# A change to a kernel

A Trainium2 kernel in Tile for eight cores. Each change is traced through the code before it is run; then its result is given, and at the end why.

## The inputs

From the reference program:

~~~python
kernel_name = 'mk_decoder_preln_d1_seqx_r8_5a46d4'
~~~

The reference program's inputs, by name, type and shape, before any split over the cores:

~~~text
x: bfloat16 [32, 128, 128]
ctx_1024: bfloat16 [32, 128, 128]
L0_attn_W_attn: bfloat16 [384, 128]
L0_attn_b_attn: bfloat16 [384]
L0_attn_W_proj: bfloat16 [128, 128]
L0_attn_b_proj: bfloat16 [128]
L0_xattn_Wk: bfloat16 [128, 128]
L0_xattn_Wv: bfloat16 [128, 128]
L0_xattn_bv: bfloat16 [128]
L0_xattn_Wq: bfloat16 [128, 128]
L0_xattn_bq: bfloat16 [128]
L0_xattn_Wo: bfloat16 [128, 128]
L0_xattn_bo: bfloat16 [128]
L0_ffn_router_w: bfloat16 [8, 128]
L0_ffn_w_gate: bfloat16 [8, 128, 256]
L0_ffn_w_up: bfloat16 [8, 128, 256]
L0_ffn_w_down: bfloat16 [8, 256, 128]
L0_ffn_sw_gate: bfloat16 [128, 256]
L0_ffn_sw_up: bfloat16 [128, 256]
L0_ffn_sw_down: bfloat16 [256, 128]
L0_ffn_gate_w: bfloat16 [1, 128]
~~~

## The kernel

This version passes the check below. Lines that stand in the diff are not repeated here, as marked.

~~~python
import numpy as np
import ml_dtypes
from contextlib import ExitStack
import concourse.bass as bass
import concourse.tile as tile
# ... lines 6 to 19 stand in the diff
def _consts():
    d2 = np.arange(0, HD // 2, dtype=np.float32)
    theta = (1.0 / 10000.0 ** (2.0 * d2 / HD)).astype(np.float32)
# ... lines 23 to 49 stand in the diff
        W = es.enter_context(tc.tile_pool(name="work", bufs=2))
        PT = es.enter_context(tc.tile_pool(name="ptile", bufs=3))
        PB = es.enter_context(tc.psum_pool(name="ps_big", bufs=2))
        PM = es.enter_context(tc.psum_pool(name="ps_m", bufs=3))
        PA = es.enter_context(tc.psum_pool(name="ps_acc", bufs=1))
        def load(eng, shape, dt, src, name):
# ... lines 56 to 69 stand in the diff
        wqx = P.tile([128, C + 1], BF, name="wqx")
        nc.sync.dma_start(out=wqx[:, 0:C], in_=ins["L0_xattn_Wq"][:])
        nc.sync.dma_start(out=wqx[:, C:C + 1], in_=ins["L0_xattn_bq"][:].unsqueeze(1))
        wkx = load(nc.sync, [128, C], BF, ins["L0_xattn_Wk"][:], "wkx")
        wvx = load(nc.sync, [128, C], BF, ins["L0_xattn_Wv"][:], "wvx")
        wox = load(nc.sync, [128, C], BF, ins["L0_xattn_Wo"][:], "wox")
        bvx = load(nc.sync, [128, 1], BF, ins["L0_xattn_bv"][:].unsqueeze(1), "bvx")
        borow = load(nc.sync, [1, C], BF, ins["L0_xattn_bo"][:].unsqueeze(0), "borow")
# ... lines 78 to 84 stand in the diff
        nc.sync.dma_start(out=wg[:, 0:8, :], in_=ins["L0_ffn_w_gate"][:].rearrange("e d f -> d e f"))
        nc.sync.dma_start(out=wg[:, 8, :], in_=ins["L0_ffn_sw_gate"][:])
        nc.sync.dma_start(out=wu[:, 0:8, :], in_=ins["L0_ffn_w_up"][:].rearrange("e d f -> d e f"))
# ... lines 88 to 315 stand in the diff
~~~

## The check

Each version is built for the chip and then run in the instruction-level simulator with its race detector on. The run must end, and the outputs must be finite and agree with the reference within bounds. A version can fail by a data race, a semaphore race, a deadlock, NaN or inf, wrong values, a read of memory that it has not written, or a refusal by the build. The simulator fills memory that was never written with NaN and refuses most reads of bytes that still belong to an earlier tile. Tile gives a tile its slot at its first write; tiles of one tag take their slots in the order in which the code first writes them, while other ready work may be reordered; a deadlock over slots is found when the kernel is built. The race detector takes semaphore waits and drains, with what follows from them, as order. Queue order serves between TensorE's matmuls and transposes, except in the row-tile case below; on another engine it does not order a compute instruction's write after an earlier compute instruction's read, whatever the distance. It also counts as data races, when nothing orders them, two engines on one PSUM bank and 32-partition quadrant, reads included; two matmuls from different row tiles of one tiling mode into one bank and quadrant; and two Pool instructions in which different Q7 cores both read or both write the same 16 partitions, the cores being counted from each operand's start partition. A wait on an engine's compute instruction covers its earlier compute instructions. Most reads of SBUF or PSUM bytes last written under another tensor's name are refused, padding included.

## Change 1, to the kernel above

~~~diff
--- before.py
+++ after.py
@@ -6,14 +6,19 @@
 from concourse import mybir
 from concourse.kernels.custom_comms.mesh import tile_mesh_allgather_device
 F32 = mybir.dt.float32
+I32 = mybir.dt.int32
 BF = mybir.dt.bfloat16
 FH = mybir.dt.float16
 ALU = mybir.AluOpType
 ACT = mybir.ActivationFunctionType
 AX = mybir.AxisListType
+ENG = mybir.EngineType
 B, T, C, NH, HD, E, F = 4, 128, 128, 16, 8, 8, 256
 G, GB = 2, 2
 GT = GB * T
+SC1 = float(1.0 / np.sqrt(HD))
+SC2 = float(1.0 / np.sqrt(C))
+DEN_LO, DEN_HI = 1e-28, 1e30
 def input_shard_spec():
     s = (("core_a", "core_b", "hbm"), None, None)
     return {"x": s, "ctx_1024": s}
@@ -23,27 +28,24 @@
     ang = np.einsum("n,d->nd", np.arange(1, T + 1, dtype=np.float32), theta)
     ang = np.concatenate([ang, ang], axis=-1)
     f = (np.cos(ang) + np.sin(ang)).astype(np.float32)
-    frep = np.tile(f.T, (NH, 1))
-    hm = np.zeros((128, 4), np.float32)
+    frep = np.tile(f.T, (NH, 1)).astype(np.float32)
+    perm = np.arange(T).reshape(T // 2, 2).T.reshape(-1)
+    fq = np.zeros((128, 4, T), np.float32)
     for c in range(128):
-        hm[c, (c % 32) // 8] = 1.0
-    eps = np.full((128, 1), 1e-5, np.float32)
-    cf = np.concatenate([frep, hm, eps], axis=1).astype(np.float32)
-    ident = np.eye(128, dtype=np.float32)
-    tri = (np.arange(128)[:, None] <= np.arange(128)[None, :]).astype(np.float32)
-    cb = np.concatenate([ident, tri], axis=1).astype(ml_dtypes.bfloat16)
-    sel = np.zeros((9, 9, 128), np.float32)
-    for e in range(9):
-        sel[e, e, :] = 1.0
-    return cf, cb, ident.astype(np.float16), sel.reshape(9, -1).astype(np.float16)
+        fq[c, (c % 32) // 8] = frep[c, perm]
+    cf = np.concatenate([frep, fq.reshape(128, -1)], axis=1).astype(np.float32)
+    tri = (np.arange(T)[:, None] <= perm[None, :]).astype(np.float32)
+    pm = (np.arange(T)[:, None] == perm[None, :]).astype(np.float32)
+    cb = np.concatenate([pm, tri], axis=1).astype(ml_dtypes.bfloat16)
+    sh = np.roll(np.eye(128, dtype=np.float32), 64, axis=1).astype(np.float16)
+    return cf, cb, sh
 def kernel(tc: tile.TileContext, ins: dict, outs: list) -> None:
     nc = tc.nc
     out = outs[0]
-    cf_np, cb_np, ih_np, sel_np = _consts()
+    cf_np, cb_np, sh_np = _consts()
     cf_d = nc.inline_tensor(cf_np, name="const_f32")
     cb_d = nc.inline_tensor(cb_np, name="const_bf16")
-    ih_d = nc.inline_tensor(ih_np, name="const_idh")
-    sel_d = nc.inline_tensor(sel_np, name="const_sel")
+    sh_d = nc.inline_tensor(sh_np, name="const_shift")
     V, S, PE, GP = nc.vector, nc.scalar, nc.tensor, nc.gpsimd
     with ExitStack() as es:
         P = es.enter_context(tc.tile_pool(name="persist", bufs=1))
@@ -56,14 +58,29 @@
             t = P.tile(shape, dt, name=name)
             eng.dma_start(out=t[:], in_=src)
             return t
+        ones = P.tile([128, 128], BF, name="ones")
+        GP.memset(ones[:], 1.0)
+        ih = P.tile([128, 128], FH, name="ih")
+        ib = P.tile([128, 128], BF, name="ib")
+        for dst in (ib, ih):
+            GP.affine_select(out=dst[:], in_=ones[:], pattern=[[-1, 128]], compare_op=ALU.is_equal, fill=0.0,
+                             base=0, channel_multiplier=1)
+        eps = P.tile([128, 1], F32, name="eps")
+        V.memset(eps[:], 1e-5)
+        vaug = P.tile([128, B, NH, HD + 1], FH, name="vaug")
+        V.memset(vaug[:], 1.0)
+        v2 = P.tile([128, B, C + 1], BF, name="v2")
+        V.memset(v2[:], 1.0)
+        onesb = ones
+        xv = ins["x"][:].rearrange("b t d -> t b d")
+        x_sb = P.tile([128, B, C], BF, name="x_sb")
+        nc.sync.dma_start(out=x_sb[:, 0:2, :], in_=xv[:, 0:2, :])
+        wat = load(nc.scalar, [128, 3, C], BF, ins["L0_attn_W_attn"][:].rearrange("(g c) d -> c g d", g=3), "wat")
         S.preload_act_table_set("natural_log_exp_and_others")
-        xv = ins["x"][:].rearrange("b t d -> t b d")
-        x_sb = [load(nc.sync, [128, GB, C], BF, xv[:, g * GB:(g + 1) * GB, :], f"x{g}") for g in range(G)]
-        ih = load(nc.scalar, [128, C], FH, ih_d[:, :], "ih")
-        wat = load(nc.scalar, [128, 3, C], BF, ins["L0_attn_W_attn"][:].rearrange("(g c) d -> c g d", g=3), "wat")
-        cb = load(nc.sync, [128, 2 * C], BF, cb_d[:, :], "cb")
+        nc.sync.dma_start(out=x_sb[:, 2:4, :], in_=xv[:, 2:4, :])
+        cf = load(nc.scalar, [128, 5 * T], F32, cf_d[:, :], "cf")
         batt = load(nc.sync, [128, 3], BF, ins["L0_attn_b_attn"][:].rearrange("(g c) -> c g", g=3), "batt")
-        cf = load(nc.sync, [128, cf_np.shape[1]], F32, cf_d[:, :], "cf")
+        cb = load(nc.scalar, [128, 2 * C], BF, cb_d[:, :], "cb")
         wpr = load(nc.sync, [128, C], BF, ins["L0_attn_W_proj"][:], "wpr")
         bprow = load(nc.sync, [1, C], BF, ins["L0_attn_b_proj"][:].unsqueeze(0), "bprow")
         ctx_sb = load(nc.sync, [128, B, C], BF, ins["ctx_1024"][:].rearrange("b t d -> t b d"), "ctx_sb")
@@ -78,7 +95,6 @@
         rw = P.tile([9, C], BF, name="rw")
         nc.sync.dma_start(out=rw[0:8, :], in_=ins["L0_ffn_router_w"][:])
         nc.sync.dma_start(out=rw[8:9, :], in_=ins["L0_ffn_gate_w"][:])
-        sel = load(nc.sync, [9, 9 * 128], FH, sel_d[:, :], "sel")
         wg = P.tile([128, 9, F], BF, name="wg")
         wu = P.tile([128, 9, F], BF, name="wu")
         wd = P.tile([128, 9, 2, C], BF, name="wd")
@@ -88,228 +104,288 @@
         nc.sync.dma_start(out=wu[:, 8, :], in_=ins["L0_ffn_sw_up"][:])
         nc.sync.dma_start(out=wd[:, 0:8, :, :], in_=ins["L0_ffn_w_down"][:].rearrange("e (k p) d -> p e k d", p=128))
         nc.sync.dma_start(out=wd[:, 8, :, :], in_=ins["L0_ffn_sw_down"][:].rearrange("(k p) d -> p k d", p=128))
-        ib, tri = cb[:, 0:128], cb[:, 128:256]
-        frep, hm, eps = cf[:, 0:128], cf[:, 128:132], cf[:, 132:133]
-        onesb = P.tile([1, 512], BF, name="onesb")
-        GP.memset(onesb[:], 1.0)
-        vaug = P.tile([128, B, NH, HD + 1], FH, name="vaug")
-        GP.memset(vaug[:], 1.0)
-        v2 = P.tile([128, B, C + 1], BF, name="v2")
-        GP.memset(v2[:], 1.0)
-        def layernorm_T(srcs, g, tag, evac):
-            st = W.tile([128, GB, 6], F32, name="st", tag="st" + tag)
-            mv = W.tile([128, GB, 2], F32, name="mv", tag="mv" + tag)
-            rs = W.tile([128, GB], F32, name="rs", tag="rs" + tag)
-            for b in range(GB):
-                V.bn_stats(out=st[:, b, :], in_=srcs[b])
-                V.bn_aggr(out=mv[:, b, :], in_=st[:, b, :])
-            S.activation(out=rs[:], in_=mv[:, :, 1], func=ACT.Ln, bias=eps)
-            S.activation(out=rs[:], in_=rs[:], func=ACT.Exp, scale=-0.5)
-            xn = W.tile([128, GB, C], FH, name="xn", tag="xn" + tag)
-            tp = PM.tile([128, GB, T], FH, name="tp", tag="m")
-            for b in range(GB):
-                V.tensor_scalar(out=xn[:, b, :], in0=srcs[b], scalar1=mv[:, b, 0:1], scalar2=rs[:, b:b + 1],
-                                op0=ALU.subtract, op1=ALU.mult)
-                PE.transpose(tp[:, b, :], xn[:, b, :], ih[:])
-            xT = P.tile([128, GB, T], FH, name="xT" + tag + str(g))
-            evac(out=xT[:], in_=tp[:])
-            return xT
-        wT_ps = PM.tile([128, 4, C], BF, name="wT_ps", tag="m")
+        shf = load(nc.sync, [128, C], FH, sh_d[:, :], "shf")
+        frep, fq = cf[:, 0:T], cf[:, T:5 * T].rearrange("c (h t) -> c h t", h=4)
+        pmat, tri = cb[:, 0:128], cb[:, 128:256]
+        def norm(src, tag, dst):
+            st = W.tile([128, 6], F32, name="st", tag="st")
+            mv = W.tile([128, 2], F32, name="mv", tag="mv")
+            rs = W.tile([128, 1], F32, name="rs", tag="rs")
+            V.bn_stats(out=st[:], in_=src)
+            V.bn_aggr(out=mv[:], in_=st[:])
+            S.activation(out=rs[:], in_=mv[:, 1:2], func=ACT.Ln, bias=eps[:])
+            r = S.activation(out=rs[:], in_=rs[:], func=ACT.Exp, scale=-0.5)
+            V.tensor_scalar(out=dst, in0=src, scalar1=mv[:, 0:1], scalar2=rs[:], op0=ALU.subtract, op1=ALU.mult)
+            return r
+        def transp(dst, src, ev):
+            tp = PM.tile([128, T], FH, name="tp", tag="m")
+            PE.transpose(tp[:], src, ih[:])
+            ev(out=dst, in_=tp[:])
+        wT_ps = PM.tile([128, 3, C], BF, name="wT_ps", tag="m")
         wT = P.tile([128, 4, C], BF, name="wT")
         for i in range(3):
-            PE.transpose(wT_ps[:, i, :], wat[:, i, :], ib)
-        PE.transpose(wT_ps[:, 3, :], wpr[:], ib)
-        S.copy(out=wT[:], in_=wT_ps[:])
+            PE.transpose(wT_ps[:, i, :], wat[:, i, :], ib[:])
+        S.copy(out=wT[:, 0:3, :], in_=wT_ps[:])
         qm, kT = [], []
-        for g in range(G):
-            xT = layernorm_T([x_sb[g][:, b, :] for b in range(GB)], g, "a", V.tensor_copy)
-            ps = PM.tile([128, 2, GB, T], F32, name="qk_ps", tag="m")
-            for i in range(2):
-                PE.matmul(ps[:, i], lhsT=wT[:, i, :], rhs=xT[:], start=True, stop=True)
-            vps = PM.tile([128, GB, C], F32, name="vps", tag="m")
-            for b in range(GB):
-                PE.matmul(vps[:, b, :], lhsT=xT[:, b, :], rhs=wT[:, 2, :], start=True, stop=True)
-            qT = W.tile([128, GB, T], FH, name="qT", tag="qT")
-            kt = P.tile([128, GB, T], FH, name=f"kT{g}")
-            for i, dst in ((0, qT), (1, kt)):
-                V.scalar_tensor_tensor(out=dst[:], in0=ps[:, i], scalar=batt[:, i:i + 1],
-                                       in1=frep.unsqueeze(1).to_broadcast([128, GB, T]), op0=ALU.add, op1=ALU.mult)
-            q4 = P.tile([128, 4, GB, T], FH, name=f"qm{g}")
-            for h in range(4):
-                if h % 2 == 0:
-                    V.tensor_scalar(out=q4[:, h], in0=qT[:], scalar1=hm[:, h:h + 1], scalar2=None, op0=ALU.mult)
-                else:
-                    GP.tensor_scalar(out=q4[:, h], in0=qT[:], scalar1=hm[:, h:h + 1], scalar2=None, op0=ALU.mult)
-            S.copy(out=vaug[:, g * GB:(g + 1) * GB, :, 0:HD], in_=vps[:].rearrange("k b (h d) -> k b h d", h=NH))
+        def qkv(b):
+            xn = W.tile([128, C], FH, name="xn1", tag="xn1")
+            norm(x_sb[:, b, :], "a", xn[:])
+            xT = W.tile([128, T], FH, name="xT1", tag="xT1")
+            transp(xT[:], xn[:], V.tensor_copy)
+            ps = PM.tile([128, 3, T], F32, name="qkv_ps", tag="m")
+            PE.matmul(ps[:, 1], lhsT=wT[:, 1, :], rhs=xT[:], start=True, stop=True)
+            PE.matmul(ps[:, 0], lhsT=wT[:, 0, :], rhs=xT[:].rearrange("c (p j) -> c j p", j=2), start=True, stop=True)
+            PE.matmul(ps[:, 2], lhsT=xT[:], rhs=wT[:, 2, :], start=True, stop=True)
+            kt = P.tile([128, T], FH, name=f"kT{b}")
+            q4 = P.tile([128, 4, T], FH, name=f"qm{b}")
+            V.scalar_tensor_tensor(out=kt[:], in0=ps[:, 1], scalar=batt[:, 1:2], in1=frep, op0=ALU.add, op1=ALU.mult)
+            V.scalar_tensor_tensor(out=q4[:], in0=ps[:, 0].unsqueeze(1).to_broadcast([128, 4, T]), scalar=batt[:, 0:1], in1=fq,
+                                   op0=ALU.add, op1=ALU.mult)
+            S.copy(out=vaug[:, b, :, 0:HD], in_=ps[:, 2].rearrange("k (h d) -> k h d", h=NH))
             qm.append(q4)
             kT.append(kt)
-        ypss = []
-        for g in range(G):
-            yps = PA.tile([128, GB, NH, 16], F32, name="yps", tag="y")
-            ypss.append(yps)
+        def attn(b, yv):
+            for half in range(2):
+                sps = PB.tile([128, 2, 512], F32, name="sps", tag="big")
+                for jj in range(2):
+                    j = half * 2 + jj
+                    PE.matmul(sps[:, jj, :], lhsT=kT[b][32 * j:32 * j + 32, :], rhs=qm[b][32 * j:32 * j + 32, :, :], start=True, stop=True)
+                pt = PT.tile([128, 8, T], BF, name="pt", tag="pt")
+                S.activation(out=pt[:], in_=sps[:], func=ACT.Exp, scale=SC1)
+                pm = PT.tile([128, 8, T], BF, name="pm", tag="pm")
+                if half == 0:
+                    GP.affine_select(out=pm[:].rearrange("k h (j p) -> k h j p", j=2), in_=pt[:].rearrange("k h (j p) -> k h j p", j=2),
+                                     pattern=[[0, 8], [1, 2], [2, T // 2]], compare_op=ALU.is_ge, fill=0.0, base=0, channel_multiplier=-1)
+                else:
+                    V.tensor_tensor(out=pm[:], in0=pt[:], in1=tri.unsqueeze(1).to_broadcast([128, 8, T]), op=ALU.mult)
+                for hh in range(8):
+                    h = half * 8 + hh
+                    PE.matmul(yv[:, h, 0:HD + 1], lhsT=pm[:, hh, :], rhs=vaug[:, b, h, :], start=True, stop=True)
+        def attn_exact(b, yv):
+            tps = PM.tile([128, T], BF, name="tps", tag="m")
+            PE.transpose(tps[:], tri, ib[:])
+            neg = W.tile([128, T], F32, name="neg", tag="neg")
+            V.tensor_scalar(out=neg[:], in0=tps[:], scalar1=-1.0, scalar2=1e30, op0=ALU.add, op1=ALU.mult)
+            for half in range(2):
+                sps = PB.tile([128, 2, 4, T], F32, name="spx", tag="big")
+                for jj in range(2):
+                    j = half * 2 + jj
+                    for h in range(4):
+                        PE.matmul(sps[:, jj, h, :], lhsT=qm[b][32 * j:32 * j + 32, h, :], rhs=kT[b][32 * j:32 * j + 32, :], start=True, stop=True)
+                sm = W.tile([128, 8, T], F32, name="sm", tag="sm", bufs=1)
+                V.tensor_tensor(out=sm[:], in0=sps[:].rearrange("q j h k -> q (j h) k"), in1=neg[:].unsqueeze(1).to_broadcast([128, 8, T]), op=ALU.add)
+                mxx = W.tile([128, 8], F32, name="mxx", tag="mxx")
+                V.tensor_reduce(out=mxx[:], in_=sm[:], axis=AX.X, op=ALU.max)
+                V.tensor_tensor(out=sm[:], in0=sm[:], in1=mxx[:].unsqueeze(2).to_broadcast([128, 8, T]), op=ALU.subtract)
+                pt = PT.tile([128, 8, T], BF, name="ptx", tag="pt")
+                S.activation(out=pt[:], in_=sm[:], func=ACT.Exp, scale=SC1)
+                tpx = PM.tile([128, 8, T], BF, name="tpx", tag="m")
+                for hh in range(8):
+                    PE.transpose(tpx[:, hh, :], pt[:, hh, :], ib[:])
+                pm = PT.tile([128, 8, T], BF, name="pmx", tag="pm")
+                V.tensor_copy(out=pm[:], in_=tpx[:])
+                for hh in range(8):
+                    h = half * 8 + hh
+                    PE.matmul(yv[:, h, 0:HD + 1], lhsT=pm[:, hh, :], rhs=vaug[:, b, h, :], start=True, stop=True)
+        cc = {}
+        def proj_prep():
+            wps = PM.tile([128, 2, C], BF, name="wps", tag="m")
+            PE.transpose(wps[:, 0, :], wpr[:], ib[:])
+            V.tensor_copy(out=wT[:, 3, :], in_=wps[:, 0, :])
+            bps = PM.tile([1, 512], F32, name="bps", tag="m")
+            PE.matmul(bps[:, 0:C], lhsT=batt[:, 2:3], rhs=wT[:, 3, :], start=True, stop=False)
+            PE.matmul(bps[:, 0:C], lhsT=onesb[0:1, 0:1], rhs=bprow[:], start=False, stop=True)
+            bp4 = P.tile([1, C], BF, name="bp4")
+            V.tensor_copy(out=bp4[:], in_=bps[:, 0:C])
+            cc["bp4"] = bp4
+        def ctx_prep():
+            ctp = PM.tile([128, B + 1, T], BF, name="ctp", tag="m")
+            for b in range(B):
+                PE.transpose(ctp[:, b, :], ctx_sb[:, b, :], ib[:])
+            PE.transpose(ctp[:, B, :], wox[:], ib[:])
+            ctxT = P.tile([128, B + 1, T], BF, name="ctxT")
+            V.tensor_copy(out=ctxT[:], in_=ctp[:])
+            woT = ctxT[:, B, :]
+            mps = PM.tile([128, 512], F32, name="mps", tag="m")
+            PE.matmul(mps[:, 0:C + 1], lhsT=wkx[:], rhs=wqx[:], start=True, stop=True)
+            PE.matmul(mps[:, C + 1:2 * C + 1], lhsT=wvx[:], rhs=woT, start=True, stop=True)
+            mb = P.tile([128, 2 * C + 1], BF, name="mb")
+            V.tensor_copy(out=mb[:], in_=mps[:, 0:2 * C + 1])
+            b2s = PM.tile([1, 512], F32, name="b2s", tag="m")
+            PE.matmul(b2s[:, 0:C], lhsT=bvx[:], rhs=woT, start=True, stop=False)
+            PE.matmul(b2s[:, 0:C], lhsT=onesb[0:1, 0:1], rhs=borow[:], start=False, stop=True)
+            bo4 = P.tile([1, B, C], BF, name="bo4")
+            V.tensor_copy(out=bo4[:], in_=b2s[:, 0:C].unsqueeze(1).to_broadcast([1, B, C]))
+            kps = PM.tile([128, B, T], F32, name="kps", tag="m")
+            PE.matmul(kps[:], lhsT=mb[:, 0:C], rhs=ctxT[:, 0:B, :], start=True, stop=True)
+            kpT = P.tile([128, B, T], FH, name="kpT")
+            V.tensor_copy(out=kpT[:], in_=kps[:])
+            v2ps = PM.tile([128, B, C], F32, name="v2ps", tag="m")
+            for b in range(B):
+                PE.matmul(v2ps[:, b, :], lhsT=ctxT[:, b, :], rhs=mb[:, C + 1:2 * C + 1], start=(b == 0), stop=False, skip_group_check=True)
+            PE.matmul(v2ps[:], lhsT=onesb[0:1, 0:T], rhs=bo4[:], start=False, stop=True, skip_group_check=True)
+            V.tensor_copy(out=v2[:, :, 0:C], in_=v2ps[:])
+            bkps = PM.tile([128, 512], F32, name="bkps", tag="m")
+            for b in range(B):
+                PE.matmul(bkps[:, b:b + 1], lhsT=ctxT[:, b, :], rhs=mb[:, C:C + 1], start=True, stop=True)
+            bk = P.tile([128, B], F32, name="bk")
+            V.tensor_scalar(out=bk[:], in0=bkps[:, 0:B], scalar1=SC2, scalar2=None, op0=ALU.mult)
+            rwp = PM.tile([128, 16], BF, name="rwp", tag="m")
+            PE.transpose(rwp[:, 0:9], rw[:], ib[0:9, 0:9])
+            rwT = P.tile([128, 9], BF, name="rwT")
+            V.tensor_copy(out=rwT[:], in_=rwp[:, 0:9])
+            cc.update(ctxT=ctxT, mb=mb, kpT=kpT, bk=bk, rwT=rwT)
+        x2 = [P.tile([128, C], F32, name=f"x2_{b}") for b in range(B)]
+        x2h = [P.tile([128, C], FH, name=f"x2h_{b}") for b in range(B)]
+        xn3 = [P.tile([128, C], FH, name=f"xn3_{b}") for b in range(B)]
+        n3T = [P.tile([128, GB, T], FH, name=f"n3T_{g}") for g in range(G)]
+        D = [P.tile([128, 9, T], FH, name=f"D_{b}") for b in range(B)]
+        dens = [P.tile([128, GB, NH + 1], F32, name=f"dens_{g}") for g in range(G)]
+        last_exp = [None]
+        def chain(b, yv, exact=False):
+            g, gb = b // GB, b % GB
+            y = W.tile([128, NH, HD], FH, name="y", tag="y")
+            den = W.tile([128, NH], F32, name="den", tag="den") if exact else dens[g][:, gb, 0:NH]
+            V.tensor_copy(out=den[:], in_=yv[:, :, HD])
+            V.tensor_tensor(out=y[:], in0=yv[:, :, 0:HD], in1=den[:].unsqueeze(2).to_broadcast([128, NH, HD]), op=ALU.divide)
+            x1p = PM.tile([128, C], F32, name="x1p", tag="m")
+            PE.matmul(x1p[:], lhsT=pmat, rhs=x_sb[:, b, :], start=True, stop=False)
+            PE.matmul(x1p[:], lhsT=onesb[0:1, 0:T], rhs=cc["bp4"][:], start=False, stop=False)
+            yT = W.tile([128, T], FH, name="yT", tag="yT")
+            transp(yT[:], y[:].rearrange("q h d -> q (h d)"), V.tensor_copy)
+            PE.matmul(x1p[:], lhsT=yT[:], rhs=wT[:, 3, :], start=False, stop=True)
+            x1 = W.tile([128, C], F32, name="x1", tag="x1")
+            xn2 = W.tile([128, C], FH, name="xn2", tag="xn2")
+            norm(x1p[:], "b", xn2[:])
+            S.copy(out=x1[:], in_=x1p[:])
+            n2T = W.tile([128, T], FH, name="n2T", tag="n2T")
+            transp(n2T[:], xn2[:], V.tensor_copy)
+            s2 = PM.tile([128, T], F32, name="s2", tag="m")
+            p2 = W.tile([128, T], BF, name="p2", tag="p2")
+            if not exact:
+                PE.matmul(s2[:], lhsT=cc["kpT"][:, b, :], rhs=n2T[:], start=True, stop=True)
+                S.activation(out=p2[:], in_=s2[:], func=ACT.Exp, bias=cc["bk"][:, b:b + 1], scale=SC2)
+            else:
+                PE.matmul(s2[:], lhsT=n2T[:], rhs=cc["kpT"][:, b, :], start=True, stop=False)
+                PE.matmul(s2[:], lhsT=cc["mb"][:, C:C + 1].to_broadcast([128, T]), rhs=cc["ctxT"][:, b, :], start=False, stop=True)
+                m2 = W.tile([128, 1], F32, name="m2", tag="m2")
+                V.tensor_reduce(out=m2[:], in_=s2[:], axis=AX.X, op=ALU.max)
+                V.tensor_scalar(out=m2[:], in0=m2[:], scalar1=-SC2, scalar2=None, op0=ALU.mult)
+                pq = W.tile([128, T], BF, name="pq", tag="pq")
+                S.activation(out=pq[:], in_=s2[:], func=ACT.Exp, bias=m2[:], scale=SC2)
+                pqT = PM.tile([128, T], BF, name="pqT", tag="m")
+                PE.transpose(pqT[:], pq[:], ib[:])
+                V.tensor_copy(out=p2[:], in_=pqT[:])
+            o2 = PM.tile([128, C + 1], F32, name="o2", tag="m")
+            PE.matmul(o2[:], lhsT=p2[:], rhs=v2[:, b, :], start=True, stop=True)
+            V.scalar_tensor_tensor(out=x2[b][:], in0=o2[:, 0:C], scalar=o2[:, C:C + 1], in1=x1[:], op0=ALU.divide, op1=ALU.add)
+            if not exact:
+                V.tensor_copy(out=dens[g][:, gb, NH:NH + 1], in_=o2[:, C:C + 1])
+            norm(x2[b][:], "c", xn3[b][:])
+            GP.tensor_copy(out=x2h[b][:], in_=x2[b][:])
+            transp(n3T[g][:, gb, :], xn3[b][:], V.tensor_copy)
+            lg = PM.tile([128, 16], F32, name="lg", tag="m")
+            PE.matmul(lg[:, 0:9], lhsT=n3T[g][:, gb, :], rhs=cc["rwT"][:], start=True, stop=True)
+            mx = W.tile([128, 8], F32, name="mx", tag="mx")
+            V.max(out=mx[:], in_=lg[:, 0:8])
+            z = W.tile([128, 9], F32, name="z", tag="z")
+            V.tensor_scalar(out=z[:, 0:8], in0=lg[:, 0:8], scalar1=mx[:, 0:1], scalar2=None, op0=ALU.subtract)
+            V.tensor_scalar(out=z[:, 8:9], in0=lg[:, 8:9], scalar1=-1.0, scalar2=None, op0=ALU.mult)
+            ez = W.tile([128, 9], F32, name="ez", tag="ez")
+            r = S.activation(out=ez[:], in_=z[:], func=ACT.Exp)
+            keep = W.tile([128, 8], F32, name="keep", tag="keep")
+            V.scalar_tensor_tensor(out=keep[:], in0=lg[:, 0:8], scalar=mx[:, 1:2], in1=ez[:, 0:8], op0=ALU.is_ge, op1=ALU.mult)
+            dn = W.tile([128, 2], F32, name="dn", tag="dn")
+            V.tensor_reduce(out=dn[:, 0:1], in_=ez[:, 0:8], axis=AX.X, op=ALU.add)
+            V.tensor_scalar(out=dn[:, 1:2], in0=ez[:, 8:9], scalar1=1.0, scalar2=None, op0=ALU.add)
+            rdn = W.tile([128, 2], F32, name="rdn", tag="rdn")
+            V.reciprocal(out=rdn[:], in_=dn[:])
+            cw = W.tile([128, 9], FH, name="cw", tag="cw")
+            V.tensor_scalar(out=cw[:, 0:8], in0=keep[:], scalar1=rdn[:, 0:1], scalar2=None, op0=ALU.mult)
+            V.tensor_copy(out=cw[:, 8:9], in_=rdn[:, 1:2])
+            for lo, hi in ((0, 2), (2, 9)):
+                GP.affine_select(out=D[b][:, lo:hi, :], in_=cw[:, lo:hi].unsqueeze(2).to_broadcast([128, hi - lo, T]), pattern=[[0, hi - lo], [-1, T]],
+                                 compare_op=ALU.is_equal, fill=0.0, base=0, channel_multiplier=1)
+            last_exp[0] = r
+        def ffn(g, acc, first_silu=None):
             for b in range(GB):
-                for half in range(2):
-                    sps = PB.tile([128, 2, 512], F32, name="sps", tag="big")
-                    for jj in range(2):
-                        j = half * 2 + jj
-                        PE.matmul(sps[:, jj, :], lhsT=kT[g][32 * j:32 * j + 32, b, :],
-                                  rhs=qm[g][32 * j:32 * j + 32, :, b, :], start=True, stop=True)
-                    pt = PT.tile([128, 8, T], BF, name="pt", tag="pt")
-                    S.activation(out=pt[:], in_=sps[:], func=ACT.Exp, scale=float(1.0 / np.sqrt(HD)))
-                    pm = PT.tile([128, 8, T], BF, name="pm", tag="pm")
-                    if half == 0:
-                        GP.affine_select(out=pm[:], in_=pt[:], pattern=[[0, 8], [1, T]], compare_op=ALU.is_ge,
-                                         fill=0.0, base=0, channel_multiplier=-1)
-                    else:
-                        V.tensor_tensor(out=pm[:], in0=pt[:], in1=tri.unsqueeze(1).to_broadcast([128, 8, T]), op=ALU.mult)
-                    for hh in range(8):
-                        h = half * 8 + hh
-                        PE.matmul(yps[:, b, h, 0:HD + 1], lhsT=pm[:, hh, :], rhs=vaug[:, g * GB + b, h, :], start=True, stop=True)
-            if g == 0:
-                bps = PM.tile([1, 512], F32, name="bps", tag="m")
-                PE.matmul(bps[:, 0:C], lhsT=batt[:, 2:3], rhs=wT[:, 3, :], start=True, stop=False)
-                PE.matmul(bps[:, 0:C], lhsT=onesb[:, 0:1], rhs=bprow[:], start=False, stop=True)
-                bp4 = P.tile([1, GB, C], BF, name="bp4")
-                V.tensor_copy(out=bp4[:], in_=bps[:, 0:C].unsqueeze(1).to_broadcast([1, GB, C]))
-                ctp = PM.tile([128, B + 1, T], BF, name="ctp", tag="m")
-                for b in range(B):
-                    PE.transpose(ctp[:, b, :], ctx_sb[:, b, :], ib)
-                PE.transpose(ctp[:, B, :], wox[:], ib)
-                ctxT = P.tile([128, B + 1, T], BF, name="ctxT")
-                V.tensor_copy(out=ctxT[:], in_=ctp[:])
-                woT = ctxT[:, B, :]
-                mps = PM.tile([128, 512], F32, name="mps", tag="m")
-                PE.matmul(mps[:, 0:C + 1], lhsT=wkx[:], rhs=wqx[:], start=True, stop=True)
-                PE.matmul(mps[:, C + 1:2 * C + 1], lhsT=wvx[:], rhs=woT, start=True, stop=True)
-                mb = P.tile([128, 2 * C + 1], BF, name="mb")
-                V.tensor_copy(out=mb[:], in_=mps[:, 0:2 * C + 1])
-                b2s = PM.tile([1, 512], F32, name="b2s", tag="m")
-                PE.matmul(b2s[:, 0:C], lhsT=bvx[:], rhs=woT, start=True, stop=False)
-                PE.matmul(b2s[:, 0:C], lhsT=onesb[:, 0:1], rhs=borow[:], start=False, stop=True)
-                bo4 = P.tile([1, B, C], BF, name="bo4")
-                V.tensor_copy(out=bo4[:], in_=b2s[:, 0:C].unsqueeze(1).to_broadcast([1, B, C]))
-                kps = PM.tile([128, B, T], F32, name="kps", tag="m")
-                PE.matmul(kps[:], lhsT=mb[:, 0:C], rhs=ctxT[:, 0:B, :], start=True, stop=True)
-                kpT = P.tile([128, B, T], FH, name="kpT")
-                V.tensor_copy(out=kpT[:], in_=kps[:])
-                v2ps = PM.tile([128, B, C], F32, name="v2ps", tag="m")
-                for b in range(B):
-                    PE.matmul(v2ps[:, b, :], lhsT=ctxT[:, b, :], rhs=mb[:, C + 1:2 * C + 1], start=(b == 0), stop=False, skip_group_check=True)
-                PE.matmul(v2ps[:], lhsT=onesb[:, 0:T], rhs=bo4[:], start=False, stop=True, skip_group_check=True)
-                V.tensor_copy(out=v2[:, :, 0:C], in_=v2ps[:])
-                bkps = PM.tile([128, 512], F32, name="bkps", tag="m")
-                for b in range(B):
-                    PE.matmul(bkps[:, b:b + 1], lhsT=ctxT[:, b, :], rhs=mb[:, C:C + 1], start=True, stop=True)
-                bk = P.tile([128, B], F32, name="bk")
-                V.tensor_scalar(out=bk[:], in0=bkps[:, 0:B], scalar1=float(1.0 / np.sqrt(C)), scalar2=None, op0=ALU.mult)
-                rwp = PM.tile([128, 16], BF, name="rwp", tag="m")
-                PE.transpose(rwp[:, 0:9], rw[:], ib[0:9, 0:9])
-                rwT = P.tile([128, 9], BF, name="rwT")
-                V.tensor_copy(out=rwT[:], in_=rwp[:, 0:9])
-        x2s, x3T, cwTs = [], [], []
-        for g in range(G):
-            yps = ypss[g]
-            rden = W.tile([128, GB, NH], F32, name="rden", tag="rden")
-            V.reciprocal(out=rden[:], in_=yps[:, :, :, HD])
-            y = W.tile([128, GB * NH, HD], FH, name="y", tag="y")
-            V.tensor_tensor(out=y[:], in0=yps[:].rearrange("q b h e -> q (b h) e")[:, :, 0:HD],
-                            in1=rden[:].rearrange("q b h -> q (b h)").unsqueeze(2).to_broadcast([128, GB * NH, HD]), op=ALU.mult)
-            x1p = PM.tile([128, GB, C], F32, name="x1p", tag="m")
-            for b in range(GB):
-                PE.matmul(x1p[:, b, :], lhsT=ib, rhs=x_sb[g][:, b, :], start=(b == 0), stop=False, skip_group_check=True)
-                PE.matmul(x1p[:, b, :], lhsT=onesb[:, 0:T], rhs=bp4[:, b, :], start=False, stop=False, skip_group_check=True)
-            ytp = PM.tile([128, GB, T], FH, name="ytp", tag="m")
-            y2 = y[:].rearrange("q (b h) d -> q b (h d)", b=GB)
-            for b in range(GB):
-                PE.transpose(ytp[:, b, :], y2[:, b, :], ih[:])
-            yT = W.tile([128, GB, T], FH, name="yT", tag="yT")
-            V.tensor_copy(out=yT[:], in_=ytp[:])
-            for b in range(GB):
-                PE.matmul(x1p[:, b, :], lhsT=yT[:, b, :], rhs=wT[:, 3, :], start=False, stop=True, skip_group_check=True)
-            x1 = W.tile([128, GB, C], F32, name="x1", tag="x1")
-            S.copy(out=x1[:], in_=x1p[:])
-            n2T = layernorm_T([x1p[:, b, :] for b in range(GB)], g, "b", V.tensor_copy)
-            s2 = PM.tile([128, GB, T], F32, name="s2", tag="m")
-            p2 = W.tile([128, GB, T], BF, name="p2", tag="p2")
-            o2 = PM.tile([128, GB, 256], F32, name="o2", tag="m")
-            for b in range(GB):
-                bb = g * GB + b
-                PE.matmul(s2[:, b, :], lhsT=kpT[:, bb, :], rhs=n2T[:, b, :], start=True, stop=True)
-            for b in range(GB):
-                bb = g * GB + b
-                S.activation(out=p2[:, b, :], in_=s2[:, b, :], func=ACT.Exp, bias=bk[:, bb:bb + 1], scale=float(1.0 / np.sqrt(C)))
-                PE.matmul(o2[:, b, 0:C + 1], lhsT=p2[:, b, :], rhs=v2[:, bb, :], start=True, stop=True)
-            rd2 = W.tile([128, GB], F32, name="rd2", tag="rd2")
-            V.reciprocal(out=rd2[:], in_=o2[:, :, C])
-            x2 = P.tile([128, GB, C], F32, name=f"x2{g}")
-            for b in range(GB):
-                V.scalar_tensor_tensor(out=x2[:, b, :], in0=o2[:, b, 0:C], scalar=rd2[:, b:b + 1], in1=x1[:, b, :], op0=ALU.mult, op1=ALU.add)
-            n3T = layernorm_T([x2[:, b, :] for b in range(GB)], g, "c", V.tensor_copy)
-            lgp = PM.tile([128, GB, 16], F32, name="lgp", tag="m")
-            for b in range(GB):
-                PE.matmul(lgp[:, b, 0:9], lhsT=n3T[:, b, :], rhs=rwT[:], start=True, stop=True)
-            lg = W.tile([128, GB, 9], F32, name="lg", tag="lg")
-            V.tensor_copy(out=lg[:], in_=lgp[:, :, 0:9])
-            mx = W.tile([128, GB, 8], F32, name="mx", tag="mx")
-            for b in range(GB):
-                V.max(out=mx[:, b, :], in_=lg[:, b, 0:8])
-            z = W.tile([128, GB, 9], F32, name="z", tag="z")
-            V.tensor_tensor(out=z[:, :, 0:8], in0=lg[:, :, 0:8], in1=mx[:, :, 0:1].to_broadcast([128, GB, 8]), op=ALU.subtract)
-            V.tensor_scalar(out=z[:, :, 8:9], in0=lg[:, :, 8:9], scalar1=-1.0, scalar2=None, op0=ALU.mult)
-            ez = W.tile([128, GB, 9], F32, name="ez", tag="ez")
-            S.activation(out=ez[:], in_=z[:], func=ACT.Exp)
-            keep = W.tile([128, GB, 8], F32, name="keep", tag="keep")
-            V.tensor_tensor(out=keep[:], in0=lg[:, :, 0:8], in1=mx[:, :, 1:2].to_broadcast([128, GB, 8]), op=ALU.is_ge)
-            dn = W.tile([128, GB, 2], F32, name="dn", tag="dn")
-            V.tensor_reduce(out=dn[:, :, 0], in_=ez[:, :, 0:8], axis=AX.X, op=ALU.add)
-            V.tensor_scalar(out=dn[:, :, 1:2], in0=ez[:, :, 8:9], scalar1=1.0, scalar2=None, op0=ALU.add)
-            rdn = W.tile([128, GB, 2], F32, name="rdn", tag="rdn")
-            V.reciprocal(out=rdn[:], in_=dn[:])
-            V.tensor_tensor(out=keep[:], in0=keep[:], in1=ez[:, :, 0:8], op=ALU.mult)
-            cw = W.tile([128, GB, 9], FH, name="cw", tag="cw")
-            V.tensor_tensor(out=cw[:, :, 0:8], in0=keep[:], in1=rdn[:, :, 0:1].to_broadcast([128, GB, 8]), op=ALU.mult)
-            V.tensor_copy(out=cw[:, :, 8:9], in_=rdn[:, :, 1:2])
-            cwp = PM.tile([9, GB, T], FH, name="cwp", tag="m")
-            for b in range(GB):
-                PE.transpose(cwp[:, b, :], cw[:, b, :], ih[:])
-            cwT = W.tile([9, GB, T], FH, name="cwT", tag="cwT")
-            V.tensor_copy(out=cwT[:], in_=cwp[:])
-            x2s.append(x2)
-            x3T.append(n3T)
-            cwTs.append(cwT)
-        for g in range(G):
-            acc = PA.tile([128, GB, C], F32, name="acc", tag="y")
-            n3T, cwT = x3T[g], cwTs[g]
+                for j in range(2):
+                    h = slice(64 * j, 64 * j + 64)
+                    PE.matmul(acc[:, j, :], lhsT=(ih if b == j else shf)[h, :], rhs=x2h[g * GB + b][h, :],
+                              start=(b == 0 and j == 0), stop=False, skip_group_check=True)
             for e0 in range(0, 9, 2):
                 ne = min(2, 9 - e0)
                 gp = PB.tile([128, 2, 2, GT], F32, name="gp", tag="big")
                 for i in range(ne):
                     for k in range(2):
-                        PE.matmul(gp[:, i, k, :], lhsT=wg[:, e0 + i, k * 128:(k + 1) * 128], rhs=n3T[:], start=True, stop=True)
+                        PE.matmul(gp[:, i, k, :], lhsT=wg[:, e0 + i, k * 128:(k + 1) * 128], rhs=n3T[g][:], start=True, stop=True)
                 sg = W.tile([128, 2, 2, GT], BF, name="sg", tag="sg", bufs=3)
-                S.activation(out=sg[:, 0:ne], in_=gp[:, 0:ne], func=ACT.Silu)
-                bc = PM.tile([128, 2, GB, T], F32, name="bc", tag="m")
-                for i in range(ne):
-                    PE.matmul(bc[:, i], lhsT=sel[:, (e0 + i) * 128:(e0 + i + 1) * 128], rhs=cwT[:], start=True, stop=True)
+                r = S.activation(out=sg[:, 0:ne], in_=gp[:, 0:ne], func=ACT.Silu)
+                if first_silu is not None:
+                    first_silu.append(r)
+                xps = PM.tile([128, 2, GB, T], F32, name="xps", tag="m")
+                for b in range(GB):
+                    PE.matmul(xps[:, 0:ne, b, :], lhsT=xn3[g * GB + b][:], rhs=D[g * GB + b][:, e0:e0 + ne, :], start=True, stop=True)
                 xc = W.tile([128, 2, GT], FH, name="xc", tag="xc", bufs=3)
-                V.tensor_tensor(out=xc[:, 0:ne], in0=bc[:, 0:ne].rearrange("p e b t -> p e (b t)"),
-                                in1=n3T[:].rearrange("p b t -> p (b t)").unsqueeze(1).to_broadcast([128, ne, GT]), op=ALU.mult)
+                S.copy(out=xc[:, 0:ne], in_=xps[:, 0:ne].rearrange("p e b t -> p e (b t)"))
                 for i in range(ne):
                     e = e0 + i
                     up = PM.tile([128, 2, GT], F32, name="up", tag="m")
                     for k in range(2):
                         PE.matmul(up[:, k, :], lhsT=wu[:, e, k * 128:(k + 1) * 128], rhs=xc[:, i, :], start=True, stop=True)
-                    hT = W.tile([128, 2, GT], BF, name="hT", tag="hT", bufs=3)
-                    V.tensor_tensor(out=hT[:], in0=up[:], in1=sg[:, i], op=ALU.mult)
-                    for b in range(GB):
+                    hT = W.tile([128, 2, GB, 2, 64], BF, name="hT", tag="hT", bufs=3)
+                    V.tensor_tensor(out=hT[:].rearrange("f k b j p -> f k (b j p)"), in0=up[:], in1=sg[:, i], op=ALU.mult)
+                    for j in range(2):
                         for k in range(2):
-                            PE.matmul(acc[:, b, :], lhsT=hT[:, k, b * T:(b + 1) * T], rhs=wd[:, e, k, :],
-                                      start=(e == 0 and b == 0 and k == 0), stop=(e == 8 and k == 1), skip_group_check=True)
-            mine = P.tile([128, GT], BF, name=f"mine{g}")
-            V.tensor_tensor(out=mine[:].rearrange("p (b c) -> p b c", b=GB), in0=acc[:], in1=x2s[g][:], op=ALU.add)
+                            PE.matmul(acc[:, j, :], lhsT=hT[:, k, :, j, :], rhs=wd[:, e, k, :], start=False, stop=(e == 8 and k == 1), skip_group_check=True)
+        def flag(g):
+            n = GB * (NH + 1)
+            dv = dens[g][:].rearrange("p b n -> p (b n)")
+            ok = W.tile([128, n], F32, name="ok", tag="ok")
+            V.tensor_scalar(out=ok[:], in0=dv, scalar1=DEN_LO, scalar2=None, op0=ALU.is_ge)
+            okb = W.tile([128, n], BF, name="okb", tag="okb")
+            V.scalar_tensor_tensor(out=okb[:], in0=dv, scalar=DEN_HI, in1=ok[:], op0=ALU.is_le, op1=ALU.mult)
+            cnt = PM.tile([1, n], F32, name="cnt", tag="m")
+            PE.matmul(cnt[:], lhsT=ones[:, 0:1], rhs=okb[:], start=True, stop=True)
+            tot = W.tile([1, 1], F32, name="tot", tag="tot")
+            V.tensor_reduce(out=tot[:], in_=cnt[:], axis=AX.X, op=ALU.add)
+            fl = P.tile([1, 1], I32, name=f"fl{g}")
+            V.tensor_scalar(out=fl[:], in0=tot[:], scalar1=float(128 * n) - 0.5, scalar2=None, op0=ALU.is_lt)
+            return nc.values_load(fl[:], min_val=0, max_val=1, engines=[ENG.PE, ENG.Activation, ENG.DVE, ENG.Pool])
+        yall = PA.tile([128, 2, NH, 16], F32, name="yall", tag="y")
+        qkv(0)
+        qkv(1)
+        attn(0, yall[:, 0])
+        qkv(2)
+        proj_prep()
+        attn(1, yall[:, 1])
+        qkv(3)
+        ctx_prep()
+        chain(0, yall[:, 0])
+        attn(2, yall[:, 0])
+        chain(1, yall[:, 1])
+        attn(3, yall[:, 1])
+        chain(2, yall[:, 0])
+        chain(3, yall[:, 1])
+        silus = []
+        for g in range(G):
+            fv = flag(g)
+            acc = PA.tile([128, 2, C], F32, name="acc", tag="y")
+            ffn(g, acc, silus if g == 0 else None)
+            if g == 0:
+                for r in silus:
+                    tc.add_manual_dep(r.ins, last_exp[0].ins.name, mybir.DependencyInfo(mybir.DependencyClass.NoSync, mybir.DependencyReason.DATA), reason="table order")
+            with tc.If(fv > 0):
+                for b in range(g * GB, g * GB + GB):
+                    yx = PM.tile([128, NH, 16], F32, name="yx", tag="m")
+                    attn_exact(b, yx)
+                    chain(b, yx, exact=True)
+                ffn(g, acc)
+            mine = P.tile([128, 2, C], BF, name=f"mine{g}")
+            V.tensor_copy(out=mine[:, 0, :], in_=acc[:, 0, :])
+            S.copy(out=mine[:, 1, :], in_=acc[:, 1, :])
             every = P.tile([128, 8, GT], BF, name=f"every{g}")
-            tile_mesh_allgather_device(tc, every[:], mine[:], "R p f -> S p R f", replica_groups=[list(range(8))])
-            ov = out[:].rearrange("(r b) t d -> b t r d", r=8)
-            ev = every[:].rearrange("p r (b d) -> p b r d", b=GB)
-            for b in range(GB):
-                (nc.sync if b == 0 else nc.scalar).dma_start(out=ov[g * GB + b], in_=ev[:, b])
+            tile_mesh_allgather_device(tc, every[:], mine[:].rearrange("p j d -> p (j d)"), "R p f -> S p R f", replica_groups=[list(range(8))])
+            ov = out[:].rearrange("(r g b) t d -> g r (b t d)", r=8, g=G)[g].rearrange("r (p f) -> p r f", p=128)
+            for i, eng in enumerate((nc.sync, nc.scalar)):
+                eng.dma_start(out=ov[:, 4 * i:4 * i + 4, :], in_=every[:, 4 * i:4 * i + 4, :])
~~~

### Trace

1. Hunks in the diff's order.
- Header: adds `I32`, `ENG`, `SC1`, `SC2`, `DEN_LO`, `DEN_HI`.
- `_consts`: replaces identity, head mask and `sel` by `fq`, `pm`, `tri` with permuted columns, and `sh` (identity rolled by 64).
- Set-up: `ones`, `ih`, `ib`, `eps`, `vaug`, `v2` are filled on chip; `x_sb` becomes one tile of four batches; the DMAs are reordered, `sel` goes, `shf` comes.
- `layernorm_T` becomes `norm` plus `transp`, per batch; PSUM tag "m".
- `qkv`, `attn`, `attn_exact`, `chain`: per-batch forms; beside them `proj_prep`, `ctx_prep`; tags "m", "big", "pt", "pm".
- `ffn`: the residual enters `acc` by matmul; routing weights enter through diagonals `D`.
- `flag`, `tc.If`: a range test on the denominators and a fallback.
- Tail: `mine` is written by two engines, and the output mapping follows the new row order.

2. PSUM space. "big" holds `[128, 2, 512]` F32 = 4096 bytes, two banks, with 2 slots: 4 banks. "m" has 3 slots; among its largest tiles are `xps` (2·2·128·4 = 2048 bytes), `up` (2048) and `tpx` (8·128·2 = 2048), one bank each. "y" holds `yall`, 2·16·16·4 = 2048 bytes, one bank. The sum is 4+3+1 = 8 banks, which fits. `v2ps` and `kps` are 2048 bytes each as well.

3. First writers of new names. `ones` is memset by Pool before both `affine_select` calls read it. `vaug` and `v2` are memset whole, then columns 0:HD and 0:C are overwritten, so the ones column stays. `wT[:, 3, :]` is written in `proj_prep`, which precedes every `chain` in the code. `cc["bp4"]` likewise. `dens[g]` gets 0:NH and column NH from both batches before `flag(g)`: 2·17 = 34 columns, all written. `D[b]` gets 0:2 and 2:9, all nine. For the last trip e0 = 8, ne = 1, only slices `0:ne` of `xps`, `sg` and `xc` are read. No unwritten read appears.

4. Permutation. `perm` puts token 2p+j at column 64j+p. `qkv` feeds queries through `"c (p j) -> c j p"`, matching `fq`. The mask in half 0 uses pattern `[[0, 8], [1, 2], [2, T // 2]]`, value j+2p−k ≥ 0, matching `tri`. `pmat` carries x rows to the same order. In `ffn`, `hT[:, k, :, j, :]` has columns (b, p), so `acc` partition 64b+p, column block j holds token 2p+j of batch b. Output `(b t d)` split into 128 rows of 256 gives row 64b+p, column 128j+d. These agree.

5. Do the VectorE operands obey the one-PSUM-tensor rule? `y` takes `yv` from PSUM and `den` from SBUF. `x2` takes `o2[:, 0:C]` with pointer scalar `o2[:, C:C + 1]` and SBUF `x1`. The Trainium skill's PSUM page says that pointer scalars do not count. `keep` takes `lg` from PSUM, the other two from SBUF. Pool's compute reads only SBUF: `pt`, `cw`, `x2`, `ones`. Closed.

6. Slots. In `chain`, `x1p` stays open while `tp` for `yT` is written and evacuated; two of three "m" slots are used. Then, outside the fallback, `n2T`'s `tp`, `s2`, `o2`, `n3T`'s `tp` and `lg` follow in turn. In the fallback `yx` is held while `tps` is already free and `tpx` passes through; then `x1p` and `tp` make three at most, with `yx` freed by the divide before `tp` is needed. `acc` needs the single "y" slot, freed once `chain(3, ...)` has divided. The Silu instructions depend on `chain(3)`'s last Exp, which needs none of the Silu results. No cycle is seen.

7. Row tiles in the scores. `kT[b][32 * j:32 * j + 32, :]` uses row group 32j, writing `sps[:, jj, :]`. Each jj covers 512 F32 = one bank, so j=0 and j=1 land in different banks; half 1 takes the other slot, and a reused slot waits for the Exp that read it. In `attn_exact`, the four h of one jj share one row tile and one bank, and jj again splits banks. Closed.

8. Row tiles in `ffn`. The lines are `h = slice(64 * j, 64 * j + 64)` and `PE.matmul(acc[:, j, :], lhsT=(ih if b == j else shf)[h, :], rhs=x2h[g * GB + b][h, :], ...)`. By hand for g = 0:
- b=0, j=0: partitions 0–63 of `ih` and `x2h[0]`, output `acc` bytes 0–511.
- b=0, j=1: partitions 64–127 of `shf` and `x2h[0]`, output bytes 512–1023.
- b=1, j=0: partitions 0–63 of `shf` and `x2h[1]`, output bytes 0–511.
- b=1, j=1: partitions 64–127 of `ih` and `x2h[1]`, output bytes 512–1023.

Does j separate banks here as in step 7? `acc` is `[128, 2, C]` F32, 1024 bytes per partition, so both halves lie in one 2 KiB bank. Each output covers 128 partitions, thus all four quadrants. The contraction of 64 rows at start 0 and at start 64 makes two row tiles of the same 64-row mode.

9. Does anything order these pairs? Their operands come from Pool (`x2h`, `ih`) and a DMA (`shf`). Waits on those producers say nothing about the completion of the preceding matmul of the other row tile. No other engine reads `acc` between them, and no manual dependency is added for these matmuls; the only `add_manual_dep` ties Silu to Exp. Queue order is the sole relation, and it does not serve across row tiles. The Trainium skill's PSUM page states that different row tiles may not access the same bank at once, that software must synchronise them, and that such a pair into one bank and quadrant raises the collision error or gives wrong sums. Disjoint columns do not help, since the rule goes by bank and quadrant. The pair b=0, j=0 then b=0, j=1 already meets it, on every schedule, before any FFN expert result.

10. Remaining places. `start` is set only at b=0, j=0, clearing the bank's bits; j=1's first write would then overwrite, correct if ordered. `mine` is read from `acc` by VectorE and ScalarE, a bank pair between engines that semaphores generated for same-bank access keep apart. Elsewhere K is 128, or 1 for the bias rows (a single row tile), so no second pair of this kind appears.

11. Weighing. Space, slots, first writes and the permutation close. The certain fault is the residual loop of `ffn`: 64-row tiles at rows 0 and 64 write one bank of `acc` back to back with nothing but queue order between them. The forecast is a data race in PSUM, met at the first `ffn(0, acc, ...)`.

Verdict before the run: it fails with a data race (chance of passing: 6 in 100).

### Result

The version was refused by the build.

~~~text
AssertionError: matmul: the stationary operand (lhsT) lowers to [[512, 128], [128, 2], [1, 64]], which must be a [K, M] pattern with exactly one free dimension (got 3 dims including the partition dim); slice or rearrange lhsT so its free dims merge (the compiler back end: "RHS AP can only have one free dimension")
~~~

## Trying a fix

The message refuses a stationary operand with two free dimensions, [128, 2] and [1, 64]. `hT` is `[128, 2, GB, 2, 64]`, so its row is 512 elements; `hT[:, k, :, j, :]` steps 128 over b and then runs over 64 values of p, so j in between prevents a merge. Change 1's `hT` matmul into `acc` set it off. A repair can lay out each (k, j) as 128 adjacent columns in (b, p) order. Splitting the multiplication by j does this with at most three free dimensions per operand. No other printed `lhsT` has two unmerged ones. Separately, steps 8 and 9 found two row tiles in one `acc` bank; the patch also cures that, by full-K matmuls writing 64-partition halves.

~~~diff
--- before.py
+++ after.py
@@ -311,7 +311,7 @@
             for b in range(GB):
                 for j in range(2):
-                    h = slice(64 * j, 64 * j + 64)
-                    PE.matmul(acc[:, j, :], lhsT=(ih if b == j else shf)[h, :], rhs=x2h[g * GB + b][h, :],
-                              start=(b == 0 and j == 0), stop=False, skip_group_check=True)
+                    h = slice(64 * b, 64 * b + 64)
+                    PE.matmul(acc[h, j, :], lhsT=(ih if b == j else shf)[:, h], rhs=x2h[g * GB + b][:],
+                              start=(j == 0), stop=False, skip_group_check=True)
             for e0 in range(0, 9, 2):
                 ne = min(2, 9 - e0)
@@ -334,9 +334,11 @@
                     for k in range(2):
                         PE.matmul(up[:, k, :], lhsT=wu[:, e, k * 128:(k + 1) * 128], rhs=xc[:, i, :], start=True, stop=True)
-                    hT = W.tile([128, 2, GB, 2, 64], BF, name="hT", tag="hT", bufs=3)
-                    V.tensor_tensor(out=hT[:].rearrange("f k b j p -> f k (b j p)"), in0=up[:], in1=sg[:, i], op=ALU.mult)
+                    hT = W.tile([128, 2, 2, GT // 2], BF, name="hT", tag="hT", bufs=3)
                     for j in range(2):
+                        V.tensor_tensor(out=hT[:, :, j, :].rearrange("f k (b p) -> f k b p", b=GB),
+                                        in0=up[:].rearrange("f k (b j p) -> f k b j p", b=GB, j=2)[:, :, :, j, :],
+                                        in1=sg[:, i].rearrange("f k (b j p) -> f k b j p", b=GB, j=2)[:, :, :, j, :], op=ALU.mult)
                         for k in range(2):
-                            PE.matmul(acc[:, j, :], lhsT=hT[:, k, :, j, :], rhs=wd[:, e, k, :], start=False, stop=(e == 8 and k == 1), skip_group_check=True)
+                            PE.matmul(acc[:, j, :], lhsT=hT[:, k, j, :], rhs=wd[:, e, k, :], start=False, stop=(e == 8 and k == 1), skip_group_check=True)
         def flag(g):
             n = GB * (NH + 1)
~~~

Each `hT[:, k, j, :]` is now 128 adjacent columns, in `acc`'s row order. The residual columns of block b in `ih` or `shf` select exactly rows of block j, so K is 128 with one row tile; `start` at j = 0 clears each b's two quadrants before j = 1. `hT` keeps its size. The new risks are the 64-column tile at partition 64 and the fallback, which the build had not reached. Those unseen lines keep the odds near even. Chance of passing: 57 in 100.

The patched version stopped with an error in the simulator.

~~~text
concourse.bass_interp.WorkerFailure: Worker process crashed during simulation: 1 (exit code 1), 2 (exit code 1), 3 (exit code 1), 4 (exit code 1), 5 (exit code 1), 6 (exit code 1), 7 (exit code 1), 8 (exit code 1)
Worker 1 raised NotImplementedError: DVE TensorTensor wait:S[DVE_88]>=30 out=[dt.float16@y_392_set:[[128, 128], [1, 128]]] in=[dt.float32@yall_195_set:[[512, 128], [16, 16], [1, 8]], dt.float32@dens_0_193_set:[[34, 128], [1, 16], [0, 8]]] op=AluOpType.divide  update:S[DVE_88]++1 layer=timed_kernel: divide has no VectorE implementation on trn2 (neuron-cc rejects it); use GpSimd
(The other workers' errors are in this exception's `raised`, and on stderr.)
~~~

### A second try, on top of the first

The run shows the first fault gone: the build accepts the new `hT` slices, and a fault it hid now shows in the simulator. The printed error, worker 1's, refuses a VectorE TensorTensor with `op=AluOpType.divide`: divide has no VectorE implementation on trn2. The operands `y_392_set`, `yall_195_set` and `dens_0_193_set` identify the `y` line of `chain`, where change 1 replaced a reciprocal and a product by `ALU.divide`. The message suggests GpSimd, but Pool cannot read `yall`, which lies in PSUM. A repair has to divide without that op, so reciprocal and multiply return, with `dens` left intact for `flag`. The `x2` line makes the same slip through `op0=ALU.divide` on `o2`; the patch mends both.

~~~diff
--- before.py
+++ after.py
@@ -248,5 +248,7 @@
             den = W.tile([128, NH], F32, name="den", tag="den") if exact else dens[g][:, gb, 0:NH]
             V.tensor_copy(out=den[:], in_=yv[:, :, HD])
-            V.tensor_tensor(out=y[:], in0=yv[:, :, 0:HD], in1=den[:].unsqueeze(2).to_broadcast([128, NH, HD]), op=ALU.divide)
+            rden = W.tile([128, NH], F32, name="rden", tag="rden")
+            V.reciprocal(out=rden[:], in_=den[:])
+            V.tensor_tensor(out=y[:], in0=yv[:, :, 0:HD], in1=rden[:].unsqueeze(2).to_broadcast([128, NH, HD]), op=ALU.mult)
             x1p = PM.tile([128, C], F32, name="x1p", tag="m")
             PE.matmul(x1p[:], lhsT=pmat, rhs=x_sb[:, b, :], start=True, stop=False)
@@ -279,5 +281,7 @@
             o2 = PM.tile([128, C + 1], F32, name="o2", tag="m")
             PE.matmul(o2[:], lhsT=p2[:], rhs=v2[:, b, :], start=True, stop=True)
-            V.scalar_tensor_tensor(out=x2[b][:], in0=o2[:, 0:C], scalar=o2[:, C:C + 1], in1=x1[:], op0=ALU.divide, op1=ALU.add)
+            rd2 = W.tile([128, 1], F32, name="rd2", tag="rd2")
+            V.reciprocal(out=rd2[:], in_=o2[:, C:C + 1])
+            V.scalar_tensor_tensor(out=x2[b][:], in0=o2[:, 0:C], scalar=rd2[:], in1=x1[:], op0=ALU.mult, op1=ALU.add)
             if not exact:
                 V.tensor_copy(out=dens[g][:, gb, NH:NH + 1], in_=o2[:, C:C + 1])
~~~

Both quotients now use operations that the passing version already used, on the same kinds of operand. `rden` and `rd2` are small SBUF tiles with two slots each, and PSUM use is unchanged. The remaining risk lies in what the simulator has not reached: the 64-column residual matmuls, the `D` products, the conditional fallback and the gather. The build has accepted all of them, which favours a pass. Chance of passing: 68 in 100.

The patched version passed the check.

The run confirms that the build takes the new `hT` layout and that no refused divide remains; the patched version was not run on a chip. The two patches together cure both faults met and keep the aims of change 1, but each quotient becomes a reciprocal and a product, and the one `hT` multiply per expert becomes two. The message refuses a TensorTensor; the `x2` line is a `scalar_tensor_tensor` that no message names, so its slip is inferred from the message's general words. The second try's "the same kinds of operand" is not exact: the reciprocal for `y` now reads `den` in SBUF, where the passing version's read PSUM. The residual rewrite met no race, yet no run tested it alone, and the pass does not prove the fallback's values.

## Why change 1 failed

The builder's message gives the deciding rule: a stationary operand has exactly one free dimension. Before the change `hT[:, k, b * T:(b + 1) * T]` was one contiguous run. The second rule, from the simulator's message, concerns the operation rather than its operands: divide has no VectorE implementation on trn2. The kernel before change 1 met it nowhere, since it multiplied by reciprocals.

On a chip. The build refuses this version, so no program exists and nothing reaches a chip.

The trace in hindsight. Step 4 quoted the deciding operand and used it only to check the token order. Working out its steps would have shown two free dimensions. The strided `"c (p j) -> c j p"` view in `qkv` is no precedent, because it is a moving operand.

Step 5 checked where the operands of the two quotients lie, but not whether VectorE has the operation. The reciprocals that the diff removes were a reason to ask.

Steps 8 and 9 name a row-tile conflict in the 64-row residual matmuls. The PSUM page supports the rule, but the build stopped first, so that race was not run. Step 9's "on every schedule" fits the check, as long as no wait of other work between the two matmuls orders them; on the chip the page forbids only access at the same time. The patched version contracts all 128 rows there, so the pair is gone.

Step 10's "Elsewhere K is 128, or 1 for the bias rows" is false: the score matmuls of step 7 contract 32 rows, and `PE.transpose(rwp[:, 0:9], rw[:], ib[0:9, 0:9])` contracts 9. What keeps the scores clear is separate banks and the wait for a reused slot, not their K.

Step 11 ranked a fault of the run without first closing the build.

To carry over. When a change slices a multi-dimensional tile for a matmul's `lhsT`, write out the [step, count] pairs and check that the free dimensions merge into one; an index fixed between two kept axes prevents it where all three axes are longer than one element. When it brings in a new ALU operation, check that the engine has that operation, as well as where the operands lie.
